# A change to a kernel

A Trainium2 kernel in raw Bass. Each change is traced through the code before it is run; then its result is given, and at the end why.

## The inputs

From the reference program:

~~~python
kernel_name = 'mk_gnn_preln_d2_gnn_r32_5e2086'
~~~

The reference program's inputs, by name, type and shape:

~~~text
x: float32 [3125, 128]
src: int32 [50000]
dst: int32 [50000]
edge_attr_128: float32 [50000, 128]
L0_gnn_W1: float32 [256, 128]
L0_gnn_b1: float32 [128]
L0_gnn_W2: float32 [256, 128]
L0_gnn_b2: float32 [128]
L1_gnn_u: float32 [16, 1]
L1_gnn_W1: float32 [513, 512]
L1_gnn_b1: float32 [512]
L1_gnn_W2: float32 [512, 128]
L1_gnn_b2: float32 [128]
~~~

## The kernel

This version passes the check below. Parts that the changes do not touch are left out, as marked.

~~~python
import concourse.bass as bass
from concourse import mybir
from contextlib import ExitStack
P = 128
N_NODES = 3125
D = 128
HID = 512
N_EDGES = 50000
K = 8
GE = K * P
NG = -(-N_EDGES // GE)
TP = NG * K
E_PAD = TP * P
NJ = -(-N_NODES // P)
N_LAST = N_NODES - (NJ - 1) * P
NPAD = NJ * P
W = 128
EP = N_EDGES // P
E_TAIL = N_EDGES - EP * P
NH = 64
PAD_KEY = NH * NH - 1
PAD_DST = 1 << 20
FMAX = 3.4028234663852886e38
EPS = 1e-5
R_DUMP = E_PAD
R_ZERO = E_PAD + P
HALF = NG // 2
assert NG == 2 * HALF + 1 and EP * P + E_TAIL == N_EDGES and TP - EP == 2
def over_chunks(eng, step):
    step(0, 0, True, False)
    step(0, 1, True, False)
    with eng.Fori(1, HALF) as i:
        step(i, 0, False, False)
        step(i, 1, False, False)
    step(HALF, 0, False, True)
def over_tiles(eng, step):
    step(0, True)
    with eng.Fori(1, NJ) as j:
        step(j, False)
def gnn(nc, x, src, dst, attr, w0a, b0a, w0b, b0b, u, w1, b1, w2, b2, out, table, sorted_rows, flags, running, node_scr):
    fp32, bf16, i32 = mybir.dt.float32, mybir.dt.bfloat16, mybir.dt.int32
    ALU = mybir.AluOpType
    ACT = mybir.ActivationFunctionType
    AX = mybir.AxisListType
    ds = bass.ds
    ctx = ExitStack()
    with ctx:
        def sb(name, shape, dt):
            return ctx.enter_context(nc.sbuf_tensor(name, shape, dt))
        def pb(name, shape, dt):
            return ctx.enter_context(nc.psum_tensor(name, shape, dt))
        def sem(name):
            return ctx.enter_context(nc.semaphore(name))
        def sem2(name):
            return [sem(f"{name}{s}") for s in range(2)]
# ... lines 56 to 58 left out
        accT = sb("accT", [P, NPAD + W], fp32)
# ... lines 60 to 63 left out
        iota_w = sb("iota_w", [P, W], fp32)
        tri = sb("tri", [P, P], fp32)
        ident = sb("ident", [P, P], fp32)
        identb = sb("identb", [P, P], bf16)
        ones = sb("ones", [P, P], fp32)
        zeros = sb("zeros", [P, 448], fp32)
        zerob = sb("zerob", [P, NH], bf16)
        dump_f = sb("dump_f", [P, 32], fp32)
        pdump = sb("pdump", [P, 2], fp32)
        tcol = sb("tcol", [P, TP], fp32)
        attr_sb = [sb(f"attr_sb{s}", [P, K, D], fp32) for s in range(2)]
        sorted_sb = [sb(f"sorted_sb{s}", [P, K, D], fp32) for s in range(2)]
        src_g, dst_g = [attr_sb[s][0:NG, :, :].rearrange("g k f -> g (k f)").bitcast(i32) for s in range(2)]
        srcf_g, dl_g = [sorted_sb[s][0:NG, :, :].rearrange("g k f -> g (k f)") for s in range(2)]
        base_g = sb("base_g", [NG, 1], fp32)
        base_row = sb("base_row", [1, NG], i32)
        src_col = sb("src_col", [P, NG, K], i32)
        dl_col = sb("dl_col", [P, NG, K], fp32)
        src_p = sb("src_p", [P, TP], i32)
        dst_p = sb("dst_p", [P, TP], i32)
        ki = sb("ki", [P, TP], i32)
        s_hi = sb("s_hi", [P, TP], fp32)
        s_lo = sb("s_lo", [P, TP], fp32)
        d_hi = sb("d_hi", [P, TP], fp32)
        d_lo = sb("d_lo", [P, TP], fp32)
        pos_f = sb("pos_f", [P, K], fp32)
        pos = sb("pos", [P, TP], i32)
        w0 = [sb(f"w0_{n}", [P, 2, D], fp32) for n in range(2)]
# ... lines 92 to 96 left out
        u_col = sb("u_col", [P, 1], fp32)
        bias1 = sb("bias1", [P, 4], fp32)
        w2_sb = sb("w2_sb", [P, 4, D], fp32)
        b2_sb = sb("b2_sb", [1, D], fp32)
        idx = [sb(f"idx{s}", [P, K], i32) for s in range(2)]
        rows = [sb(f"rows{s}", [P, K, 3 * D], bf16) for s in range(2)]
        onehot = [sb(f"onehot{s}", [P, K, W], bf16) for s in range(2)]
        oh_shi = [sb(f"oh_shi{s}", [P, K, NH], bf16) for s in range(2)]
        oh_slo = [sb(f"oh_slo{s}", [P, K, NH], bf16) for s in range(2)]
        oh_dhi = [sb(f"oh_dhi{s}", [P, K, NH], bf16) for s in range(2)]
        oh_dlo = [sb(f"oh_dlo{s}", [P, K, NH], bf16) for s in range(2)]
        hiT_f = sb("hiT_f", [NH, K * P], fp32)
        hiT_b = sb("hiT_b", [NH, K * P], bf16)
        same = sb("same", [P, K, P], bf16)
        before = [sb(f"before{s}", [NH, K + 1, NH], fp32) for s in range(2)]
        picked = sb("picked", [P, K, NH], fp32)
        run_sb = [sb(f"run_sb{s}", [P, K, 2 * D], fp32) for s in range(2)]
        gate = [sb(f"gate{s}", [P, 2, K], fp32) for s in range(2)]
        info = sb("info", [NH, 4, NH], fp32)
        incl = sb("incl", [NH, NH], fp32)
        off = sb("off", [NH, 1], fp32)
        info_r = sb("info_r", [32, 4, P], fp32)
        info_n = sb("info_n", [P, 4, 32], fp32)
        has = sb("has", [P, 32], fp32)
        nt1 = sb("nt1", [P, 32], fp32)
        start_idx = sb("start_idx", [P, 32], i32)
# ... lines 123 to 146 left out
        p_agg = [pb(f"p_agg{s}", [P, 512], fp32) for s in range(2)]
        p_pre = pb("p_pre", [P, 512], fp32)
# ... lines 149 to 153 left out
        consts = sem("consts")
# ... lines 155 to 165 left out
        edgesT = sem("edgesT")
# ... lines 167 to 176 left out
        infoT = sem("infoT")
        u_done = sem("u_done")
        idx_ready = sem("idx_ready")
        idx_staged = [sem2(f"idx_staged{n}_") for n in range(3)]
        idx_first = [sem2(f"idx_first{n}_") for n in range(3)]
        rows_in = [sem2(f"rows_in{n}_") for n in range(2)]
        onehot_ready = [sem2(f"onehot_ready{n}_") for n in range(2)]
        summed = [sem2(f"summed{n}_") for n in range(2)]
        added = [sem2(f"added{n}_") for n in range(2)]
        oh_ready = sem("oh_ready")
        pre_done = sem("pre_done")
        hiT_done = sem("hiT_done")
        hiT_ready = sem("hiT_ready")
        before_ready = sem("before_ready")
        eq_done = sem("eq_done")
        same_ready = sem("same_ready")
        rank_done = sem("rank_done")
        picked_ready = sem("picked_ready")
        pos_f_ready = sem("pos_f_ready")
# ... lines 196 to 234 left out
        def node_view(a, j0, j1):
            return a[j0 * P:j1 * P, :].rearrange("(j p) f -> p j f", p=P)
        @block.sync
        def _(sp):
            sp.wait_ge(memsets, 5)
            sp.dma_start(x_sb[:, 0:NJ - 1, :], node_view(x, 0, NJ - 1)).then_inc(x_in, 16)
            sp.dma_start(x_sb[0:N_LAST, NJ - 1, :], x[(NJ - 1) * P:N_NODES, :]).then_inc(x_in, 16)
            full = (NG - 1) * GE
            for t, a in ((dst_g, dst), (src_g, src)):
                sp.dma_start(t[0:NG - 1, :], a[0:full].rearrange("(g e) -> g e", e=GE)).then_inc(e_in, 16)
                sp.dma_start(t[NG - 1:NG, 0:N_EDGES - full], a[full:N_EDGES].rearrange("(o e) -> o e", o=1)).then_inc(e_in, 16)
            for t, a in ((src_p, src), (dst_p, dst)):
                sp.dma_start(t[:, 0:EP], a[0:EP * P].rearrange("(p t) -> p t", p=P)).then_inc(e_in, 16)
                sp.dma_start(t[0:E_TAIL, EP:EP + 1], a[EP * P:N_EDGES].rearrange("(p o) -> p o", o=1)).then_inc(e_in, 16)
            sp.wait_ge(consts, 1)
            sp.dma_start(flags.rearrange("(p c) o -> p (c o)", p=P), zeros[:, 0:424]).then_inc(zero_out, 16)
            sp.dma_start(sorted_rows[N_EDGES:E_PAD, :].rearrange("r f -> (r f)").rearrange("(p c) -> p c", p=P),
# ... lines 252 to 258 left out
            def load_attr(i, s, first, last):
                g = i * 2 + s
                if not first:
                    sp.wait_ge(scattered[s], i * (16 * K))
                if not last:
                    sp.dma_start(attr_sb[s][:, :, :], attr_v[:, ds(g * K, K), :]).then_inc(attr_in[s], 16)
                else:
                    sp.dma_start(attr_sb[s][:, 0:K - 2, :], attr_v[:, EP - K + 2:EP, :]).then_inc(attr_in[s], 16)
                    sp.dma_start(attr_sb[s][0:E_TAIL, K - 2, :], attr[EP * P:N_EDGES, :]).then_inc(attr_in[s], 16)
# ... lines 268 to 272 left out
            def store_run(i, s):
                g = i * 2 + s
                sp.wait_ge(run_done[s], i + 1)
                sp.dma_start(running_v[:, ds(g * K, K), :], run_sb[s][:, :, :]).then_inc(run_out[s], 16)
            def load_sorted(i, s, first, last):
                g = i * 2 + s
                if not first:
                    sp.wait_ge(run_done[s], i)
                sp.dma_start(sorted_sb[s][:, :, :], sorted_v[:, ds(g * K, K), :]).then_inc(sorted_in[s], 16)
                if s == 1:
                    store_run(i, 0)
                elif not first:
                    store_run(i - 1, 1)
            over_chunks(sp, load_sorted)
            store_run(HALF, 0)
            for j in range(NJ):
                n = P if j < NJ - 1 else N_LAST
                sp.wait_ge(y_ready, j + 1)
                sp.dma_start(out[j * P:j * P + n, :], y_sb[0:n, j, :]).then_inc(y_out, 16)
            sp.wait_ge(y_out, 16 * NJ)
        @block.gpsimd
        def _(pool):
            pool.memset(x_sb[:, NJ - 1, :], 0.0).then_inc(memsets, 1)
            pool.memset(src_g, 0).then_inc(memsets, 1)
            pool.memset(dst_g, PAD_DST).then_inc(memsets, 1)
            pool.memset(src_p[:, EP:TP], PAD_KEY).then_inc(memsets, 1)
            pool.memset(dst_p[:, EP:TP], PAD_KEY).then_inc(memsets, 1)
            pool.memset(zeros[:, :], 0.0).then_inc(consts, 1)
            pool.memset(ones[:, :], 1.0).then_inc(consts_a, 1)
            pool.memset(ident[:, :], 0.0).then_inc(consts_a, 1)
            pool.memset(identb[:, :], 0.0).then_inc(consts_a, 1)
            pool.wait_ge(consts_a, 3)
            for m in (ident, identb):
                pool.affine_select(out=m[:, :], in_=m[:, :], compare_op=ALU.not_equal, fill=1.0, base=0,
                                   pattern=[[-1, P]], channel_multiplier=1).then_inc(consts, 1)
            pool.affine_select(out=tri[:, :], in_=ones[:, :], compare_op=ALU.is_gt, fill=0.0, base=0,
                               pattern=[[1, P]], channel_multiplier=-1).then_inc(consts, 1)
            pool.iota(iota_w[:, :], pattern=[[1, W]], base=0, channel_multiplier=0,
                      allow_small_or_imprecise_dtypes=True).then_inc(consts, 1)
            pool.iota(dump_f[:, :], pattern=[[P, 32]], base=E_PAD, channel_multiplier=1,
                      allow_small_or_imprecise_dtypes=True).then_inc(consts, 1)
            pool.iota(pdump[:, 0:1], pattern=[[0, 1]], base=R_DUMP, channel_multiplier=1,
                      allow_small_or_imprecise_dtypes=True).then_inc(consts, 1)
            pool.iota(pdump[:, 1:2], pattern=[[0, 1]], base=-1, channel_multiplier=TP,
                      allow_small_or_imprecise_dtypes=True).then_inc(consts, 1)
            pool.iota(tcol[:, :], pattern=[[1, TP]], base=0, channel_multiplier=0,
                      allow_small_or_imprecise_dtypes=True).then_inc(consts, 1)
            pool.memset(zerob[:, :], 0.0).then_inc(consts, 1)
            pool.memset(accT[:, :], 0.0).then_inc(acc_zero, 1)
            pool.memset(run_sb[1][:, K - 1, 0:D], -FMAX).then_inc(consts, 1)
            pool.memset(run_sb[1][:, K - 1, D:2 * D], 0.0).then_inc(consts, 1)
            def stage(n, i, s, cols, first):
                g = i * 2 + s
                copied = pool.tensor_copy(idx[s][:, :], cols[:, ds(g * K, K)])
                if first:
                    copied.then_inc(idx_first[n][s], 1)
                    pool.wait_ge(idx_first[n][s], 1)
                else:
                    copied.then_inc(idx_staged[n][s], 1)
                    pool.wait_ge(consts, 11)
                    pool.wait_ge(idx_staged[n][s], i)
            src_cols = src_col[:, :, :].rearrange("p g k -> p (g k)")
            def gather(layer):
                def step(i, s, first, last):
                    if not first:
                        pool.wait_ge(acc_zero, 1)
                        pool.wait_ge(summed[layer][s], i)
                    stage(layer, i, s, src_cols, first)
                    for k in range(K):
                        pool.indirect_dma_start(rows[s][:, k, :], None, table[layer][:, :],
                                                bass.IndirectOffsetOnAxis(ap=idx[s][:, k:k + 1], axis=0)
                                                ).then_inc(rows_in[layer][s], 16)
                return step
            pool.wait_ge(edge_cols, 1)
            pool.wait_ge(table_out[0], 32)
            over_chunks(pool, gather(0))
            pool.wait_ge(summed[0][0], HALF + 1)
            pool.wait_ge(summed[0][1], HALF)
            pool.wait_ge(zero_out, 48)
            pool.wait_ge(idx_ready, 2)
            for j in range(NJ):
                pool.indirect_dma_start(flags[:, :], bass.IndirectOffsetOnAxis(ap=start_idx[:, j:j + 1], axis=0),
                                        ones[:, 0:1], None).then_inc(flags_out, 16)
            def scatter(i, s, first, last):
                if not first:
                    pool.wait_ge(acc_zero, 1)
                    pool.wait_ge(scattered[s], i * (16 * K))
                pool.wait_ge(attr_in[s], (i + 2 if last else i + 1) * 16)
                stage(2, i, s, pos, first)
                for k in range(K if not last else K - 1):
                    n = E_TAIL if last and k == K - 2 else P
                    pool.indirect_dma_start(sorted_rows[:, :], bass.IndirectOffsetOnAxis(ap=idx[s][0:n, k:k + 1], axis=0),
                                            attr_sb[s][0:n, k, :], None).then_inc(scattered[s], 16)
            pool.wait_ge(pos_ready, NG)
            over_chunks(pool, scatter)
            pool.wait_ge(scattered[0], 16 * K * (HALF + 1) - 16)
            pool.wait_ge(scattered[1], 16 * K * HALF)
            pool.wait_ge(table_out[1], 32)
            over_chunks(pool, gather(1))
            pool.wait_ge(run_out[0], 16 * (HALF + 1))
            pool.wait_ge(run_out[1], 16 * HALF)
            pool.wait_ge(zero_out, 48)
            pool.wait_ge(idx_ready, 3)
            pool.indirect_dma_start(fix_rows[:, :], None, running[:, :],
                                    bass.IndirectOffsetOnAxis(ap=fix_idx[:, 0:1], axis=0)).then_inc(fix_in, 16)
            pool.wait_ge(fixed_ready, 2)
            pool.indirect_dma_start(running[:, :], bass.IndirectOffsetOnAxis(ap=fix_idx[:, 0:1], axis=0),
                                    fixed[:, :], None).then_inc(fix_out, 16)
            pool.wait_ge(fix_out, 16)
            for j in range(NJ):
                pool.indirect_dma_start(agg[:, j, :], None, running[:, :],
                                        bass.IndirectOffsetOnAxis(ap=last_idx[:, j:j + 1], axis=0)).then_inc(agg_in, 16)
        @block.scalar
        def _(act):
# ... lines 387 to 395 left out
            def write_table(layer):
                act.wait_ge(parts_ready, layer + 1)
                v = parts.rearrange("p j c f -> p j (c f)")
                act.dma_start(node_view(table[layer], 0, NJ - 1), v[:, 0:NJ - 1, :]).then_inc(table_out[layer], 16)
                act.dma_start(table[layer][(NJ - 1) * P:N_NODES, :], v[0:N_LAST, NJ - 1, :]).then_inc(table_out[layer], 16)
            act.wait_ge(var_ready, 1)
            act.activation(stat[:, 2, :], stat[:, 1, :], ACT.Sqrt).then_inc(std_ready, 1)
            write_table(0)
            def rank_copies(i, s, first, last):
                c = i * 2 + s + 1
                act.wait_ge(hiT_done, c)
                if s or not first:
                    act.wait_ge(rank_done, i * 2 + s)
                act.activation(hiT_f[:, :], p_hiT[0:NH, :], ACT.Copy).then_inc(hiT_ready, 1)
                act.activation(hiT_b[:, :], p_hiT[0:NH, :], ACT.Copy).then_inc(hiT_ready, 1)
            over_chunks(act, rank_copies)
            def z_copies(layer):
                def step(j, first):
                    if not first:
                        act.wait_ge(z_done[layer], j)
                    act.activation(t_h[:, :], h_sb[:, ds(j, 1), :].rearrange("p o f -> p (o f)"), ACT.Copy).then_inc(z_h[layer], 1)
                    act.activation(t_acc[:, :], accT[:, ds(j * P, P)], ACT.Copy).then_inc(z_h[layer], 1)
                    act.wait_ge(z_T[layer], j + 1)
                    act.activation(t_hT[:, :], p_misc[:, 0:P], ACT.Copy).then_inc(z_Tc[layer], 1)
                    act.wait_ge(z_mm[layer], j + 1)
                    act.activation(t_z[:, :], p_pre[:, 0:D], ACT.Copy).then_inc(z_c[layer], 1)
                return step
            act.wait_ge(added[0][0], HALF + 1)
            act.wait_ge(added[0][1], HALF)
            over_tiles(act, z_copies(0))
            write_table(1)
            act.wait_ge(added[1][0], HALF + 1)
            act.wait_ge(added[1][1], HALF)
            over_tiles(act, z_copies(1))
            act.wait_ge(var_ready, 2)
            act.activation(stat[:, 2, :], stat[:, 1, :], ACT.Sqrt).then_inc(std_ready, 1)
            act.wait_ge(agg_in, 16 * NJ)
            act.wait_ge(ln2_ready, 1)
            act.wait_ge(idx_ready, 2)
            def mlp(j, first):
                one = ds(j, 1)
                if not first:
# ... lines 438 to 450 left out
        @block.tensor
        def _(pe):
            mm = nc.tensor.matmul
            pe.wait_ge(consts, 11)
            pe.wait_ge(edges_f, 3)
            for k in range(K):
                nc.tensor.transpose(p_misc[:, k * NG:(k + 1) * NG], dl_g[:, k * P:(k + 1) * P], ident[0:NG, 0:NG]).then_inc(edgesT, 1)
            for k in range(K):
                nc.tensor.transpose(p_rank[:, k * NG:(k + 1) * NG], srcf_g[:, k * P:(k + 1) * P], ident[0:NG, 0:NG]).then_inc(edgesT, 1)
            nc.tensor.transpose(p_pre[0:1, 0:NG], base_g[:, :], ident[0:NG, 0:NG]).then_inc(edgesT, 1)
            pe.wait_ge(edge_cols, 1)
            mm(p_rank[0:NH, 0:NH], zerob[:, :], zerob[:, :], start=True, stop=False)
            mm(p_misc[0:NH, 0:NH], zerob[:, :], zerob[:, :], start=True, stop=False)
            def count(i, s, first, last):
                pe.wait_ge(hist_oh[s], (i + 1) * 4)
                for k in range(K):
                    mm(p_rank[0:NH, 0:NH], oh_shi[s][:, k, :], oh_slo[s][:, k, :], start=False, stop=False)
                    n = mm(p_misc[0:NH, 0:NH], oh_dhi[s][:, k, :], oh_dlo[s][:, k, :], start=False, stop=False)
                n.then_inc(hist_used[s], 1)
            over_chunks(pe, count)
            mm(p_rank[0:NH, 0:NH], zerob[:, :], zerob[:, :], start=False, stop=True)
            mm(p_misc[0:NH, 0:NH], zerob[:, :], zerob[:, :], start=False, stop=True).then_inc(hist_done, 1)
            pe.wait_ge(totals, 1)
            mm(p_pre[0:NH, 0:1], tri[0:NH, 0:NH], incl[:, NH - 1:NH], start=True, stop=True).then_inc(offsets, 1)
            pe.wait_ge(w_in, 16 * 10)
            pe.wait_ge(info_in, 16)
            for k in range(4):
                nc.tensor.transpose(p_misc[:, 32 * k:32 * k + 32], info_r[:, k, :], ident[0:32, 0:32]).then_inc(infoT, 1)
            nc.tensor.transpose(p_misc[:, 260:268], w1u_b1[:, :], ident[0:8, 0:8])
            mm(p_misc[:, 256:257], ones[0:1, :], u_sb[:, :], start=True, stop=True).then_inc(u_done, 1)
            pe.wait_ge(idx_ready, 2)
            def sum_rows(layer):
                def step(i, s, first, last):
                    pe.wait_ge(rows_in[layer][s], (i + 1) * (16 * K))
                    pe.wait_ge(onehot_ready[layer][s], i + 1)
                    if not first:
                        pe.wait_ge(added[layer][s], i)
                    for k in range(K):
                        for c in range(3):
                            n = mm(p_agg[s][:, 0:W], rows[s][:, k, c * D:(c + 1) * D], onehot[s][:, k, :],
                                   start=(k == 0 and c == 0), stop=(k == K - 1 and c == 2))
                    n.then_inc(summed[layer][s], 1)
                return step
            def rank(i, s, first, last):
                g1 = i * 2 + s + 1
                pe.wait_ge(oh_ready, g1)
                if s or not first:
                    pe.wait_ge(before_ready, i * 4 + 2 * s)
                for k in range(K):
                    n = mm(p_pre[0:NH, k * NH:K * NH].rearrange("p (t l) -> p t l", l=NH), oh_shi[s][:, k, :],
                           oh_slo[s][:, k:k + 1, :].to_broadcast([P, K - k, NH]), start=(k == 0), stop=(k == K - 1))
                n.then_inc(pre_done, 1)
                if s or not first:
                    pe.wait_ge(consts, 11)
                    pe.wait_ge(hiT_ready, i * 4 + 2 * s)
                for k in range(K):
                    n = nc.tensor.transpose(p_hiT[0:NH, k * P:(k + 1) * P], oh_shi[s][:, k, :], identb[:, :])
                n.then_inc(hiT_done, 1)
                pe.wait_ge(hiT_ready, i * 4 + 2 * s + 2)
                for k in range(K):
                    n = mm(p_eq[:, k * P:(k + 1) * P], hiT_b[:, k * P:(k + 1) * P], hiT_b[:, k * P:(k + 1) * P], start=True, stop=True)
                n.then_inc(eq_done, 1)
                pe.wait_ge(same_ready, g1)
                pe.wait_ge(before_ready, i * 4 + 2 * s + 2)
                for k in range(K):
                    mm(p_rank[:, k * NH:(k + 1) * NH], hiT_f[:, k * P:(k + 1) * P], before[s][:, k, :], start=True, stop=False)
                    n = mm(p_rank[:, k * NH:(k + 1) * NH], same[:, k, :], oh_slo[s][:, k, :], start=False, stop=True)
                n.then_inc(rank_done, 1)
            agg0 = sum_rows(0)
            def both(i, s, first, last):
                rank(i, s, first, last)
                agg0(i, s, first, last)
            over_chunks(pe, both)
            def z_mms(layer):
                def step(j, first):
                    pe.wait_ge(z_h[layer], j * 2 + 2)
                    nc.tensor.transpose(p_misc[:, 0:P], t_h[:, :], ident[:, :]).then_inc(z_T[layer], 1)
                    pe.wait_ge(z_Tc[layer], j + 1)
                    mm(p_pre[:, 0:D], t_hT[:, :], w0[layer][:, 0, :], start=True, stop=False)
                    mm(p_pre[:, 0:D], ones[0:1, :], b0[layer][:, :], start=False, stop=True)
                    mm(p_rank[:, 0:D], t_acc[:, :], w0[layer][:, 1, :], start=True, stop=True).then_inc(z_mm[layer], 1)
                return step
            pe.wait_ge(pos_ready, NG)
            over_tiles(pe, z_mms(0))
            over_chunks(pe, sum_rows(1))
            pe.wait_ge(tails_ready, 2)
            mm(p_misc[:, 0:P], ones[:, :], diag[:, :], start=True, stop=True)
            for c in range(2):
                n = nc.tensor.transpose(p_misc[:, (c + 1) * P:(c + 2) * P], tail[:, c * D:(c + 1) * D], ident[:, :])
            n.then_inc(tailsT, 1)
            pe.wait_ge(carry_ready, 4)
            for c in range(2):
                n = nc.tensor.transpose(p_eq[:, c * P:(c + 1) * P], carry[:, c, 0:P], ident[:, :])
            n.then_inc(carry_back, 1)
            over_tiles(pe, z_mms(1))
            def mlp(j, first):
# ... lines 547 to 557 left out
                for c in range(4):
                    mm(p_pre[:, 0:D], hidT[:, c, :], w2_sb[:, c, :], start=(c == 0), stop=False)
                mm(p_pre[:, 0:D], ones[0:1, :], b2_sb[:, :], start=False, stop=True).then_inc(m_out, 1)
            over_tiles(pe, mlp)
        @block.vector
        def _(v):
            tt, tsc, stt, copy = nc.vector.tensor_tensor, nc.vector.tensor_scalar, nc.vector.scalar_tensor_tensor, nc.vector.tensor_copy
            steps = [0]
            def link(ins):
                steps[0] += 1
                ins.then_inc(dve, 1)
                v.wait_ge(dve, steps[0])
            def bc(a, n):
                return a.unsqueeze(2).to_broadcast([a.shape[0], a.shape[1], n])
            def layernorm_relu(nth):
                link(nc.vector.tensor_reduce(stat[:, 0, :], x_sb[:, :, :], axis=AX.X, op=ALU.add))
                link(tsc(stat[:, 0, :], stat[:, 0, :], 1.0 / D, None, ALU.mult))
                link(tt(h_sb[:, :, :], x_sb[:, :, :], bc(stat[:, 0, :], D), ALU.subtract))
                link(tt(tmp[:, :, :], h_sb[:, :, :], h_sb[:, :, :], ALU.mult))
                link(nc.vector.tensor_reduce(stat[:, 1, :], tmp[:, :, :], axis=AX.X, op=ALU.add))
                tsc(stat[:, 1, :], stat[:, 1, :], 1.0 / D, EPS, ALU.mult, ALU.add).then_inc(var_ready, 1)
                v.wait_ge(std_ready, nth)
                link(nc.vector.reciprocal(stat[:, 3, :], stat[:, 2, :]))
                link(tt(h_sb[:, :, :], h_sb[:, :, :], bc(stat[:, 3, :], D), ALU.mult))
                link(tsc(h_sb[:, :, :], h_sb[:, :, :], 0.0, None, ALU.max))
            def split_parts():
                link(copy(parts[:, :, 0, :], h_sb[:, :, :]))
                link(tt(tmp[:, :, :], h_sb[:, :, :], parts[:, :, 0, :], ALU.subtract))
                link(copy(parts[:, :, 1, :], tmp[:, :, :]))
                link(tt(tmp[:, :, :], tmp[:, :, :], parts[:, :, 1, :], ALU.subtract))
                copy(parts[:, :, 2, :], tmp[:, :, :]).then_inc(parts_ready, 1)
            v.wait_ge(x_in, 32)
            layernorm_relu(1)
            split_parts()
            v.wait_ge(e_in, 16 * 8)
            link(copy(dl_g, dst_g))
            link(nc.vector.tensor_reduce(base_g[:, :], dl_g, axis=AX.X, op=ALU.min))
            v.wait_ge(dve, steps[0])
            copy(srcf_g, src_g).then_inc(edges_f, 1)
            tsc(dl_g, dl_g, base_g[:, 0:1], None, ALU.subtract).then_inc(edges_f, 2)
            for key, hi, lo in ((src_p, s_hi, s_lo), (dst_p, d_hi, d_lo)):
                link(tsc(ki[:, :], key[:, :], 6, None, ALU.arith_shift_right))
                link(copy(hi[:, :], ki[:, :]))
                link(tsc(ki[:, :], key[:, :], NH - 1, None, ALU.bitwise_and))
                link(copy(lo[:, :], ki[:, :]))
            v.wait_ge(edgesT, 2 * K + 1)
            link(copy(dl_col[:, :, :], p_misc[:, 0:TP].rearrange("p (k g) -> p g k", g=NG)))
            link(copy(base_row[:, :], p_pre[0:1, 0:NG]))
            copy(src_col[:, :, :], p_rank[:, 0:TP].rearrange("p (k g) -> p g k", g=NG)).then_inc(edge_cols, 1)
            v.wait_ge(consts, 11)
            def which(dst_t, keys, g, n):
                return tt(dst_t[:, :, :], bc(keys[:, ds(g * K, K)], n),
                          iota_w[:, 0:n].unsqueeze(1).to_broadcast([P, K, n]), ALU.is_equal)
            def count(i, s, first, last):
                g = i * 2 + s
                if not first:
                    v.wait_ge(hist_used[s], i)
                which(oh_shi[s], s_hi, g, NH).then_inc(hist_oh[s], 1)
                which(oh_slo[s], s_lo, g, NH).then_inc(hist_oh[s], 1)
                which(oh_dhi[s], d_hi, g, NH).then_inc(hist_oh[s], 1)
                which(oh_dlo[s], d_lo, g, NH).then_inc(hist_oh[s], 1)
            over_chunks(v, count)
            v.wait_ge(hist_done, 1)
            link(copy(info[:, 1, :], p_rank[0:NH, 0:NH]))
            link(copy(info[:, 3, :], p_misc[0:NH, 0:NH]))
            nc.vector.tensor_tensor_scan(incl[:, :], ones[0:NH, 0:NH], info[:, 1, :], 0.0, ALU.mult, ALU.add).then_inc(totals, 1)
            v.wait_ge(offsets, 1)
            link(copy(off[:, :], p_pre[0:NH, 0:1]))
            link(tsc(incl[:, :], incl[:, :], off[:, 0:1], None, ALU.add))
            link(tt(info[:, 0, :], incl[:, :], info[:, 1, :], ALU.subtract))
            link(tsc(info[:, 2, :], incl[:, :], -1.0, None, ALU.add))
            copy(before[1][:, K, :], info[:, 0, :]).then_inc(info_ready, 1)
            v.wait_ge(infoT, 4)
            v.wait_ge(u_done, 1)
# ... lines 632 to 638 left out
            link(tt(nt1[:, :], nt1[:, :], has[:, :], ALU.mult))
            tt(start_idx[:, :], nt1[:, :], dump_f[:, :], ALU.add).then_inc(idx_ready, 1)
            v.wait_ge(idx_ready, 1)
            link(stt(nt1[:, :], info_n[:, 2, :], -float(R_ZERO), has[:, :], ALU.add, ALU.mult))
# ... lines 643 to 645 left out
            link(tsc(nt1[:, :], info_n[:, 1, :], 1.0, None, ALU.max))
            nc.vector.reciprocal(rcnt[:, :], nt1[:, :]).then_inc(idx_ready, 1)
            dl_cols = dl_col[:, :, :].rearrange("p g k -> p (g k)")
            def make_onehot(layer, i, s, first):
                if not first:
                    v.wait_ge(summed[layer][s], i)
                which(onehot[s], dl_cols, i * 2 + s, W).then_inc(onehot_ready[layer][s], 1)
            def add_sum(layer, i, s, very_first=False):
                v.wait_ge(summed[layer][s], i + 1)
                if s == 1:
                    v.wait_ge(added[layer][0], i + 1)
                elif not very_first:
                    v.wait_ge(added[layer][1], i)
                w = v.value_load(base_row[0:1, ds(i * 2 + s, 1)], min_val=0, max_val=NPAD)
                tt(accT[:, ds(w, W)], accT[:, ds(w, W)], p_agg[s][:, 0:W], ALU.add).then_inc(added[layer][s], 1)
            def add_before(layer, i, s, first):
                if s == 1:
                    add_sum(layer, i, 0, first)
                elif not first:
                    add_sum(layer, i - 1, 1)
            def rank(i, s, first, last):
                g = i * 2 + s
                if not first:
                    v.wait_ge(rank_done, i * 2 + s - 1)
                link2 = which(oh_shi[s], s_hi, g, NH)
                which(oh_slo[s], s_lo, g, NH).then_inc(oh_ready, 1)
                v.wait_ge(pre_done, i * 2 + s + 1)
                if s or not first:
                    v.wait_ge(before_ready, i * 4 + 2 * s)
                carried = before[1 - s][:, K:K + 1, :]
                copy(before[s][:, 0:1, :], carried).then_inc(before_ready, 1)
                tt(before[s][:, 1:K + 1, :], p_pre[0:NH, :].rearrange("p (t l) -> p t l", l=NH),
                   carried.to_broadcast([NH, K, NH]), ALU.add).then_inc(before_ready, 1)
                v.wait_ge(eq_done, i * 2 + s + 1)
                tt(same[:, :, :], p_eq[:, :].rearrange("p (k e) -> p k e", e=P),
                   tri[:, :].unsqueeze(1).to_broadcast([P, K, P]), ALU.mult).then_inc(same_ready, 1)
                v.wait_ge(rank_done, i * 2 + s + 1)
                tt(picked[:, :, :], p_rank[:, :].rearrange("p (k l) -> p k l", l=NH), oh_slo[s][:, :, :],
                   ALU.mult).then_inc(picked_ready, 1)
                v.wait_ge(picked_ready, i * 2 + s + 1)
                nc.vector.tensor_reduce(pos_f[:, :], picked[:, :, :], axis=AX.X, op=ALU.add).then_inc(pos_f_ready, 1)
                v.wait_ge(acc_zero, 1)
                v.wait_ge(pos_f_ready, i * 2 + s + 1)
                copy(pos[:, ds(g * K, K)], pos_f[:, :]).then_inc(pos_ready, 1)
            v.wait_ge(acc_zero, 1)
            def both(i, s, first, last):
                make_onehot(0, i, s, first)
                rank(i, s, first, last)
                add_before(0, i, s, first)
            over_chunks(v, both)
            add_sum(0, HALF, 0)
            def z_finish(layer):
                def step(j, first):
                    v.wait_ge(z_c[layer], j + 1)
                    stt(h_sb[:, ds(j, 1), :].rearrange("p o f -> p (o f)"), p_rank[:, 0:D], rdeg[:, ds(j, 1)], t_z[:, :],
                        ALU.mult, ALU.add).then_inc(z_done[layer], 1)
                return step
            over_tiles(v, z_finish(0))
            v.wait_ge(z_done[0], NJ)
            link(nc.vector.memset(accT[:, :], 0.0))
            link(tsc(h_sb[:, :, :], h_sb[:, :, :], 0.0, None, ALU.max))
# ... lines 707 to 722 left out
            link(tt(fix_idx[:, :], fix_f[:, 3:4], pdump[:, 0:1], ALU.add))
            nc.vector.memset(fix_f[:, 0:1], 0.0).then_inc(idx_ready, 1)
            per = 2 * K
            def run(i, s, first, last):
                g = i * 2 + s
                for c in range(2):
                    copy(gate[s][:, c, :], keep[:, c, ds(g * K, K)]).then_inc(gate_ready, 1)
                v.wait_ge(sorted_in[s], (i + 1) * 16)
                if not first:
                    v.wait_ge(run_out[s], i * 16)
                v.wait_ge(gate_ready, i * 4 + 2 * s + 2)
                for k in range(K):
                    old = run_sb[s][:, k - 1, :] if k else run_sb[1 - s][:, K - 1, :]
                    for c, (o0, o1) in enumerate(((ALU.min, ALU.max), (ALU.mult, ALU.add))):
                        if k or s or not first:
                            v.wait_ge(run_step, i * (2 * per) + s * per + 2 * k + c - 1)
                        n = stt(run_sb[s][:, k, c * D:(c + 1) * D], old[:, c * D:(c + 1) * D],
                                gate[s][:, c, k:k + 1], sorted_sb[s][:, k, :], o0, o1).then_inc(run_step, 1)
                v.wait_ge(run_step, i * (2 * per) + s * per + per)
                copy(gate[s][:, 0, 0:1], gate[s][:, 0, 1:2]).then_inc(run_done[s], 1)
            def both2(i, s, first, last):
                make_onehot(1, i, s, first)
                run(i, s, first, last)
                add_before(1, i, s, first)
            over_chunks(v, both2)
            copy(tail[:, :], run_sb[0][:, K - 1, :]).then_inc(tails_ready, 2)
            v.wait_ge(tailsT, 1)
            link(tsc(whole_row[:, 0, :], p_misc[:, 0:P], 2.0, -1.0, ALU.mult, ALU.add))
            link(tsc(whole_row[:, 0, :], whole_row[:, 0, :], FMAX, None, ALU.mult))
            link(copy(whole_row[:, 1, :], p_misc[:, 0:P]))
            nc.vector.memset(carry[:, 0, 0:1], -FMAX).then_inc(carry_ready, 1)
            nc.vector.memset(carry[:, 1, 0:1], 0.0).then_inc(carry_ready, 1)
            nc.vector.tensor_tensor_scan(carry[:, 0, 1:P + 1], whole_row[:, 0, :], p_misc[:, P:2 * P], -FMAX, ALU.min, ALU.max).then_inc(carry_ready, 1)
            nc.vector.tensor_tensor_scan(carry[:, 1, 1:P + 1], whole_row[:, 1, :], p_misc[:, 2 * P:3 * P], 0.0, ALU.mult, ALU.add).then_inc(carry_ready, 1)
            v.wait_ge(fix_in, 16)
            v.wait_ge(carry_back, 1)
            tt(fixed[:, 0:D], fix_rows[:, 0:D], p_eq[:, 0:D], ALU.max).then_inc(fixed_ready, 1)
            tt(fixed[:, D:2 * D], fix_rows[:, D:2 * D], p_eq[:, D:2 * D], ALU.add).then_inc(fixed_ready, 1)
            add_sum(1, HALF, 0)
            over_tiles(v, z_finish(1))
            v.wait_ge(z_done[1], NJ)
            link(tsc(h_sb[:, :, :], h_sb[:, :, :], 0.0, None, ALU.max))
            link(tt(x_sb[:, :, :], x_sb[:, :, :], h_sb[:, :, :], ALU.add))
            layernorm_relu(2)
            tt(x_sb[:, :, :], x_sb[:, :, :], h_sb[:, :, :], ALU.add).then_inc(ln2_ready, 1)
            v.wait_ge(ln2_ready, 1)
            def finish(j, first):
                v.wait_ge(m_out, j + 1)
                tt(y_sb[:, ds(j, 1), :].rearrange("p o f -> p (o f)"), p_pre[:, 0:D],
                   x_sb[:, ds(j, 1), :].rearrange("p o f -> p (o f)"), ALU.add).then_inc(y_ready, 1)
            over_tiles(v, finish)
_INS = ["x", "src", "dst", "edge_attr_128", "L0_gnn_W1", "L0_gnn_b1", "L0_gnn_W2", "L0_gnn_b2",
        "L1_gnn_u", "L1_gnn_W1", "L1_gnn_b1", "L1_gnn_W2", "L1_gnn_b2"]
def kernel(**inputs):
# ... lines 777 to 782 left out
    for name in _INS:
        a = np.ascontiguousarray(inputs[name])
        arrays[f"in_{name}"] = a
        args.append(nc.dram_tensor(f"in_{name}", a.shape, mb.dt.from_np(a.dtype), kind="ExternalInput").ap())
    args.append(nc.dram_tensor("out_x", (N_NODES, D), mb.dt.float32, kind="ExternalOutput").ap())
    f32, b16 = mb.dt.float32, mb.dt.bfloat16
    table = [nc.dram_tensor(f"table{n}", (N_NODES, 3 * D), b16).ap() for n in range(2)]
    sorted_rows = nc.dram_tensor("sorted_rows", (E_PAD, D), f32).ap()
    flags = nc.dram_tensor("flags", (E_PAD + 4096, 1), f32).ap()
    running = nc.dram_tensor("running", (R_ZERO + 1, 2 * D), f32).ap()
    node_scr = nc.dram_tensor("node_scr", (4, NH * NH), f32).ap()
# ... lines 794 to 797 left out
~~~

## The check

Each version is built for the chip and then run in the instruction-level simulator with its race detector on. The run must end, and the outputs must be finite and agree with the reference within bounds. A version can fail by a data race, a semaphore race, a deadlock, NaN or inf, wrong values, a read of memory that it has not written, or a refusal by the build. The simulator fills memory that was never written with NaN and refuses most reads of bytes that still belong to an earlier tile.

## Change 1, to the kernel above

~~~diff
--- before.py
+++ after.py
@@ -71,6 +71,7 @@
         dump_f = sb("dump_f", [P, 32], fp32)
         pdump = sb("pdump", [P, 2], fp32)
         tcol = sb("tcol", [P, TP], fp32)
+        run_sb0, run_sb1 = [sb(f"run_sb{s}", [P, K, 2 * D], fp32) for s in range(2)]
         attr_sb = [sb(f"attr_sb{s}", [P, K, D], fp32) for s in range(2)]
         sorted_sb = [sb(f"sorted_sb{s}", [P, K, D], fp32) for s in range(2)]
         src_g, dst_g = [attr_sb[s][0:NG, :, :].rearrange("g k f -> g (k f)").bitcast(i32) for s in range(2)]
@@ -79,6 +80,12 @@
         base_row = sb("base_row", [1, NG], i32)
         src_col = sb("src_col", [P, NG, K], i32)
         dl_col = sb("dl_col", [P, NG, K], fp32)
+        far_col = sb("far_col", [P, NG, K], fp32)
+        far_g = run_sb0[0:NG, 0:K // 2, :].rearrange("g k f -> g (k f)")
+        any_g = sb("any_g", [NG, 1], fp32)
+        any_row = sb("any_row", [1, NG], fp32)
+        any_far = sb("any_far", [1, 1], i32)
+        far_key = sb("far_key", [P, K], fp32)
         src_p = sb("src_p", [P, TP], i32)
         dst_p = sb("dst_p", [P, TP], i32)
         ki = sb("ki", [P, TP], i32)
@@ -103,14 +110,14 @@
         onehot = [sb(f"onehot{s}", [P, K, W], bf16) for s in range(2)]
         oh_shi = [sb(f"oh_shi{s}", [P, K, NH], bf16) for s in range(2)]
         oh_slo = [sb(f"oh_slo{s}", [P, K, NH], bf16) for s in range(2)]
-        oh_dhi = [sb(f"oh_dhi{s}", [P, K, NH], bf16) for s in range(2)]
-        oh_dlo = [sb(f"oh_dlo{s}", [P, K, NH], bf16) for s in range(2)]
+        oh_dhi = [run_sb0[:, 4 + s, :].bitcast(bf16).rearrange("p (k l) -> p k l", k=K) for s in range(2)]
+        oh_dlo = [run_sb0[:, 6 + s, :].bitcast(bf16).rearrange("p (k l) -> p k l", k=K) for s in range(2)]
         hiT_f = sb("hiT_f", [NH, K * P], fp32)
         hiT_b = sb("hiT_b", [NH, K * P], bf16)
         same = sb("same", [P, K, P], bf16)
         before = [sb(f"before{s}", [NH, K + 1, NH], fp32) for s in range(2)]
         picked = sb("picked", [P, K, NH], fp32)
-        run_sb = [sb(f"run_sb{s}", [P, K, 2 * D], fp32) for s in range(2)]
+        run_sb = [run_sb0, run_sb1]
         gate = [sb(f"gate{s}", [P, 2, K], fp32) for s in range(2)]
         info = sb("info", [NH, 4, NH], fp32)
         incl = sb("incl", [NH, NH], fp32)
@@ -183,6 +190,14 @@
         onehot_ready = [sem2(f"onehot_ready{n}_") for n in range(2)]
         summed = [sem2(f"summed{n}_") for n in range(2)]
         added = [sem2(f"added{n}_") for n in range(2)]
+        sums_ready = [sem("sums_ready0"), sem("sums_ready1")]
+        far_free = [sem("far_free0"), sem("far_free1")]
+        far_staged = [sem("far_staged0"), sem("far_staged1")]
+        far_rows = [sem("far_rows0"), sem("far_rows1")]
+        far_key_ready = [sem("far_key_ready0"), sem("far_key_ready1")]
+        far_onehot = [sem("far_onehot0"), sem("far_onehot1")]
+        far_summed = [sem("far_summed0"), sem("far_summed1")]
+        far_added = [sem("far_added0"), sem("far_added1")]
         oh_ready = sem("oh_ready")
         pre_done = sem("pre_done")
         hiT_done = sem("hiT_done")
@@ -343,9 +358,23 @@
                                                 bass.IndirectOffsetOnAxis(ap=idx[s][:, k:k + 1], axis=0)
                                                 ).then_inc(rows_in[layer][s], 16)
                 return step
+            def gather_again(layer):
+                pool.wait_ge(far_free[layer], 1)
+                with pool.If(pool.value_load(any_far[0:1, 0:1]) > 0):
+                    with pool.Fori(1, NG + 1) as g1:
+                        pool.wait_ge(consts, 11)
+                        pool.wait_ge(far_free[layer], g1)
+                        pool.tensor_copy(idx[0][:, :], src_cols[:, ds((g1 - 1) * K, K)]).then_inc(far_staged[layer], 1)
+                        pool.wait_ge(consts, 11)
+                        pool.wait_ge(far_staged[layer], g1)
+                        for k in range(K):
+                            pool.indirect_dma_start(rows[0][:, k, :], None, table[layer][:, :],
+                                                    bass.IndirectOffsetOnAxis(ap=idx[0][:, k:k + 1], axis=0)
+                                                    ).then_inc(far_rows[layer], 16)
             pool.wait_ge(edge_cols, 1)
             pool.wait_ge(table_out[0], 32)
             over_chunks(pool, gather(0))
+            gather_again(0)
             pool.wait_ge(summed[0][0], HALF + 1)
             pool.wait_ge(summed[0][1], HALF)
             pool.wait_ge(zero_out, 48)
@@ -369,6 +398,7 @@
             pool.wait_ge(scattered[1], 16 * K * HALF)
             pool.wait_ge(table_out[1], 32)
             over_chunks(pool, gather(1))
+            gather_again(1)
             pool.wait_ge(run_out[0], 16 * (HALF + 1))
             pool.wait_ge(run_out[1], 16 * HALF)
             pool.wait_ge(zero_out, 48)
@@ -420,12 +450,10 @@
                     act.wait_ge(z_mm[layer], j + 1)
                     act.activation(t_z[:, :], p_pre[:, 0:D], ACT.Copy).then_inc(z_c[layer], 1)
                 return step
-            act.wait_ge(added[0][0], HALF + 1)
-            act.wait_ge(added[0][1], HALF)
+            act.wait_ge(sums_ready[0], 1)
             over_tiles(act, z_copies(0))
             write_table(1)
-            act.wait_ge(added[1][0], HALF + 1)
-            act.wait_ge(added[1][1], HALF)
+            act.wait_ge(sums_ready[1], 1)
             over_tiles(act, z_copies(1))
             act.wait_ge(var_ready, 2)
             act.activation(stat[:, 2, :], stat[:, 1, :], ACT.Sqrt).then_inc(std_ready, 1)
@@ -457,6 +485,9 @@
                 nc.tensor.transpose(p_misc[:, k * NG:(k + 1) * NG], dl_g[:, k * P:(k + 1) * P], ident[0:NG, 0:NG]).then_inc(edgesT, 1)
             for k in range(K):
                 nc.tensor.transpose(p_rank[:, k * NG:(k + 1) * NG], srcf_g[:, k * P:(k + 1) * P], ident[0:NG, 0:NG]).then_inc(edgesT, 1)
+            for k in range(K):
+                nc.tensor.transpose(p_agg[0][:, k * NG:(k + 1) * NG], far_g[:, k * P:(k + 1) * P], ident[0:NG, 0:NG]).then_inc(edgesT, 1)
+            nc.tensor.transpose(p_pre[0:1, 64:64 + NG], any_g[:, :], ident[0:NG, 0:NG]).then_inc(edgesT, 1)
             nc.tensor.transpose(p_pre[0:1, 0:NG], base_g[:, :], ident[0:NG, 0:NG]).then_inc(edgesT, 1)
             pe.wait_ge(edge_cols, 1)
             mm(p_rank[0:NH, 0:NH], zerob[:, :], zerob[:, :], start=True, stop=False)
@@ -516,6 +547,18 @@
                     mm(p_rank[:, k * NH:(k + 1) * NH], hiT_f[:, k * P:(k + 1) * P], before[s][:, k, :], start=True, stop=False)
                     n = mm(p_rank[:, k * NH:(k + 1) * NH], same[:, k, :], oh_slo[s][:, k, :], start=False, stop=True)
                 n.then_inc(rank_done, 1)
+            def sum_far(layer):
+                pe.wait_ge(far_free[layer], 1)
+                with pe.If(pe.value_load(any_far[0:1, 0:1]) > 0):
+                    with pe.Fori(1, NG + 1) as g1:
+                        pe.wait_ge(far_rows[layer], g1 * (16 * K))
+                        with pe.Fori(1, NJ + 1) as c1:
+                            pe.wait_ge(far_onehot[layer], (g1 - 1) * NJ + c1)
+                            for k in range(K):
+                                for c in range(3):
+                                    n = mm(p_agg[0][:, 0:W], rows[0][:, k, c * D:(c + 1) * D], onehot[0][:, k, :],
+                                           start=(k == 0 and c == 0), stop=(k == K - 1 and c == 2))
+                            n.then_inc(far_summed[layer], 1)
             agg0 = sum_rows(0)
             def both(i, s, first, last):
                 rank(i, s, first, last)
@@ -530,9 +573,11 @@
                     mm(p_pre[:, 0:D], ones[0:1, :], b0[layer][:, :], start=False, stop=True)
                     mm(p_rank[:, 0:D], t_acc[:, :], w0[layer][:, 1, :], start=True, stop=True).then_inc(z_mm[layer], 1)
                 return step
+            sum_far(0)
             pe.wait_ge(pos_ready, NG)
             over_tiles(pe, z_mms(0))
             over_chunks(pe, sum_rows(1))
+            sum_far(1)
             pe.wait_ge(tails_ready, 2)
             mm(p_misc[:, 0:P], ones[:, :], diag[:, :], start=True, stop=True)
             for c in range(2):
@@ -592,15 +637,21 @@
             v.wait_ge(e_in, 16 * 8)
             link(copy(dl_g, dst_g))
             link(nc.vector.tensor_reduce(base_g[:, :], dl_g, axis=AX.X, op=ALU.min))
-            v.wait_ge(dve, steps[0])
             copy(srcf_g, src_g).then_inc(edges_f, 1)
+            link(tsc(far_g, dl_g, base_g[:, 0:1], float(W), ALU.subtract, ALU.is_lt))
+            link(stt(far_g, far_g, float(PAD_DST), dl_g, ALU.mult, ALU.add))
+            link(nc.vector.tensor_reduce(any_g[:, :], far_g, axis=AX.X, op=ALU.min))
+            link(tsc(any_g[:, :], any_g[:, :], float(NPAD), None, ALU.is_lt))
             tsc(dl_g, dl_g, base_g[:, 0:1], None, ALU.subtract).then_inc(edges_f, 2)
             for key, hi, lo in ((src_p, s_hi, s_lo), (dst_p, d_hi, d_lo)):
                 link(tsc(ki[:, :], key[:, :], 6, None, ALU.arith_shift_right))
                 link(copy(hi[:, :], ki[:, :]))
                 link(tsc(ki[:, :], key[:, :], NH - 1, None, ALU.bitwise_and))
                 link(copy(lo[:, :], ki[:, :]))
-            v.wait_ge(edgesT, 2 * K + 1)
+            v.wait_ge(edgesT, 3 * K + 2)
+            link(copy(far_col[:, :, :], p_agg[0][:, 0:TP].rearrange("p (k g) -> p g k", g=NG)))
+            link(nc.vector.tensor_reduce(any_row[:, 0:1], p_pre[0:1, 64:64 + NG], axis=AX.X, op=ALU.max))
+            link(copy(any_far[:, :], any_row[:, 0:1]))
             link(copy(dl_col[:, :, :], p_misc[:, 0:TP].rearrange("p (k g) -> p g k", g=NG)))
             link(copy(base_row[:, :], p_pre[0:1, 0:NG]))
             copy(src_col[:, :, :], p_rank[:, 0:TP].rearrange("p (k g) -> p g k", g=NG)).then_inc(edge_cols, 1)
@@ -692,8 +743,32 @@
                 make_onehot(0, i, s, first)
                 rank(i, s, first, last)
                 add_before(0, i, s, first)
+            def add_far(layer):
+                v.wait_ge(added[layer][0], HALF + 1)
+                nc.vector.memset(far_key[:, :], 0.0).then_inc(far_free[layer], 1)
+                v.wait_ge(far_free[layer], 1)
+                with v.If(v.value_load(any_far[0:1, 0:1]) > 0):
+                    with v.Fori(1, NG + 1) as g1:
+                        v.wait_ge(far_free[layer], g1)
+                        copy(far_key[:, :], far_col[:, :, :].rearrange("p g k -> p (g k)")[:, ds((g1 - 1) * K, K)]
+                             ).then_inc(far_key_ready[layer], 1)
+                        with v.Fori(1, NJ + 1) as c1:
+                            n = (g1 - 1) * NJ + c1
+                            v.wait_ge(far_key_ready[layer], n + g1 - 1)
+                            tt(onehot[0][:, :, :], bc(far_key[:, :], W), iota_w[:, :].unsqueeze(1).to_broadcast([P, K, W]),
+                               ALU.is_equal).then_inc(far_onehot[layer], 1)
+                            v.wait_ge(far_onehot[layer], n)
+                            tsc(far_key[:, :], far_key[:, :], -float(W), None, ALU.add).then_inc(far_key_ready[layer], 1)
+                            v.wait_ge(far_summed[layer], n)
+                            acc = accT[:, ds((c1 - 1) * W, W)]
+                            tt(acc, acc, p_agg[0][:, 0:W], ALU.add).then_inc(far_added[layer], 1)
+                            v.wait_ge(far_added[layer], n)
+                        v.wait_ge(far_key_ready[layer], g1 * (NJ + 1))
+                        nc.vector.memset(any_row[:, 1:2], 0.0).then_inc(far_free[layer], 1)
+                nc.vector.memset(any_row[:, 2:3], 0.0).then_inc(sums_ready[layer], 1)
             over_chunks(v, both)
             add_sum(0, HALF, 0)
+            add_far(0)
             def z_finish(layer):
                 def step(j, first):
                     v.wait_ge(z_c[layer], j + 1)
@@ -759,6 +834,7 @@
             tt(fixed[:, 0:D], fix_rows[:, 0:D], p_eq[:, 0:D], ALU.max).then_inc(fixed_ready, 1)
             tt(fixed[:, D:2 * D], fix_rows[:, D:2 * D], p_eq[:, D:2 * D], ALU.add).then_inc(fixed_ready, 1)
             add_sum(1, HALF, 0)
+            add_far(1)
             over_tiles(v, z_finish(1))
             v.wait_ge(z_done[1], NJ)
             link(tsc(h_sb[:, :, :], h_sb[:, :, :], 0.0, None, ALU.max))
~~~

### Trace

1. The diff, in order.
   - `run_sb0, run_sb1` are allocated earlier. New buffers: `far_col`, `any_g`, `any_row`, `any_far`, `far_key`. `far_g` is a view of `run_sb0` rows 0..3.
   - `oh_dhi`, `oh_dlo` become bf16 views of `run_sb0` rows 4..7; `run_sb` is the list of the two early tensors.
   - Eight semaphore pairs: `sums_ready`, `far_free`, `far_staged`, `far_rows`, `far_key_ready`, `far_onehot`, `far_summed`, `far_added`.
   - Pool: `gather_again(0)` and `gather_again(1)`, each after its `gather` chunks.
   - Act: the `added` waits become `sums_ready[layer]` waits.
   - PE: K transposes of `far_g` into `p_agg[0]`, one of `any_g` into `p_pre[0:1, 64:113]`; `sum_far(0)` and `sum_far(1)`.
   - Vector: one `dve` wait removed, far computation added, `edgesT` wait becomes `3 * K + 2`, three reads added; `add_far(0)` and `add_far(1)`.

2. Sizes. N_EDGES = 50000 and GE = 1024 give NG = 49, HALF = 24, TP = 392, NJ = 25, NPAD = 3200. `far_g` is 49 partitions of 4 * 256 = 1024 fp32, equal to `dl_g`. `run_sb0[:, 4 + s, :]` is 256 fp32, or 512 bf16, equal to K * NH = 8 * 64. Rows 4, 5, 6, 7 hold the four one-hots and do not meet rows 0..3. Four old buffers of 1024 bytes go, and `far_col` adds 1568 bytes, so SBUF use shrinks.

3. Does the alias in `run_sb0` collide with running values? PE reads `far_g` before `edgesT` reaches 26, and Vector waits for that. PE reads `oh_dhi` in `count`, and Vector waits `hist_done`, whose matmul follows all of them in order. `run` writes `run_sb[0]` only in `both2`. Pool's memsets touch `run_sb[1]` only. The views are closed.

4. The removed `v.wait_ge(dve, steps[0])` repeats the wait that the preceding `link` has just made, so nothing is lost. The new chain is `link(tsc(far_g...))`, `link(stt(far_g...))`, `link` of the min into `any_g`, and `link` of the compare. All finish before `tsc(dl_g...).then_inc(edges_f, 2)`. With the 1 from `srcf_g`, `edges_f` reaches PE's 3 only after both. `far_g` is written in full: all 49 rows and 1024 columns come from `dl_g`.

5. The values. A near edge gets PAD_DST + dst and a far edge keeps dst. A pad has difference above 128 and stays 2^20. `any_g` is therefore 1 only where a far node below 3200 exists. The reads of p_agg, p_pre, p_misc and p_rank wait for `edgesT` of 8 + 8 + 8 + 1 + 1 = 26 = 3K + 2. The transposes into `p_agg[0]` cover 392 of 512 columns. The two into `p_pre` occupy columns 64..112 and 0..48; by the Trainium skill's PSUM page a first-matmul flag clears bits and not data, so the first survives the second. `any_far` is written under `link` before `edge_cols`. This part holds.

6. Layer 0, pool side: `gather_again(0)` first executes `pool.wait_ge(far_free[0], 1)`, outside the `If`. The increment is the `far_key` memset in `add_far(0)`, after `over_chunks(v, both)` and `add_sum(0, HALF, 0)`. Does Vector need a later pool instruction to get there? It needs `acc_zero` (pool did it at the start), `rows_in[0]` (all 49 chunks already issued by `gather(0)`), `pre_done`, `rank_done` and `summed` from PE. None comes from pool's flags or scatter.

7. Layer 0, PE side: `sum_far(0)` stands after `over_chunks(pe, both)`, before `pos_ready`. Vector's `add_far(0)` waits `added[0][0]` of 25, fed by PE's 25th slot-0 chunk, already issued. `far_free[0]` becomes 1 and all engines proceed. Act receives `sums_ready[0]` from the closing memset; `add_sum(0, 24, 0)` waited `added[0][1]` of 24 and `add_far` waited `added[0][0]` of 25, so both old act conditions are included. Layer 0 closes.

8. Within a taken branch: trip g1 = 1 waits `far_free` of 1; c1 = 1 waits `far_key_ready` of 1 + 1 - 1 = 1, and c1 = 25 waits for 25. At the end, g1 * 26 = 26 equals one copy plus 25 subtracts. For g1 = 2, c1 = 1, the wait is 26 + 1 = 27, which is 26 plus the second copy. The last trip needs 49 * 26 = 1274, also reached. `far_onehot` and `far_summed` run to 1225. Counts agree whether or not the data takes the branch.

9. Layer 1, pool side. After `over_chunks(pool, gather(1))` pool runs `gather_again(1)`, beginning with `pool.wait_ge(far_free[1], 1)`. Only later come the `run_out` waits and the DMA into `fix_rows` with `.then_inc(fix_in, 16)`. Where is the first increment of `far_free[1]`? In `add_far(1)`, which Vector reaches after `over_chunks(v, both2)`, the `tail` copy, `v.wait_ge(tailsT, 1)`, the carry scans, `v.wait_ge(fix_in, 16)`, `v.wait_ge(carry_back, 1)`, the two `fixed` operations and `add_sum(1, HALF, 0)`. So Vector needs `fix_in` of 16 before it can raise `far_free[1]`, and pool needs `far_free[1]` before it can issue the DMA that raises `fix_in`. That is a cycle.

10. Layer 1, PE side. `sum_far(1)` executes `pe.wait_ge(far_free[1], 1)` before `pe.wait_ge(tails_ready, 2)` and the transposes that end in `n.then_inc(tailsT, 1)`. Vector stops at `v.wait_ge(tailsT, 1)`, long before `add_far(1)`. Could another instruction supply `tailsT` or `far_free[1]`? The printed code has one producer for the former. For the latter, the only others are the `any_row` memsets inside the same `add_far(1)`. So Vector waits on PE, and PE waits on Vector, independent of the data, since both waits precede their `If`. This cycle is met first.

11. The other engines do not release it. Act waits at `sums_ready[1]`, which follows in `add_far(1)`. Sync can finish `store_run(HALF, 0)` and then waits on `y_ready`. The left-out lines of `kernel` and of the semaphore setup do not reorder these streams.

12. Weighing: buffers, counts and layer 0 hold. The fault forecast is a certain hang on every schedule after the layer 1 chunks: Vector at `tailsT`, PE and pool at `far_free[1]`. The second cycle through `fix_in` would remain even without the first. No earlier race or refusal was found.

Verdict before the run: it deadlocks (chance of passing: 2 in 100).

### Result

The version deadlocked.

~~~text
DeadlockException: Deadlock detected!
simulate(): machine quiescent with 16 timeline(s) still parked — deadlock:
  core 0 I-1099: parked on SemWait { wait: SyncWait { sync_type: semaphore, id: 159, ant_name: Some("sums_ready1"), wait_mode: sem_ge_imm, wait_value: Some(1), wait_reg: None }, receive_overhead_ns: 8 }
  core 0 I-169: parked on SemWait { wait: SyncWait { sync_type: semaphore, id: 228, ant_name: Some("y_ready"), wait_mode: sem_ge_imm, wait_value: Some(1), wait_reg: None }, receive_overhead_ns: 0 }
  core 0 I-1945: parked on SemWait { wait: SyncWait { sync_type: semaphore, id: 161, ant_name: Some("far_free1"), wait_mode: sem_ge_imm, wait_value: Some(1), wait_reg: None }, receive_overhead_ns: 12 }
  core 0 I-3025: parked on SemWait { wait: SyncWait { sync_type: semaphore, id: 201, ant_name: Some("tailsT"), wait_mode: sem_ge_imm, wait_value: Some(1), wait_reg: None }, receive_overhead_ns: 7 }
[cut]
~~~

## Trying a fix

Step 10 found the cycle met first: the message parks I-1945 on far_free1 and I-3025 on tailsT, each wanting 1, with sums_ready1 and y_ready behind them. Step 9's fix_in cycle needs mending too. The message is cut after these four of 16 timelines.

~~~diff
--- before.py
+++ after.py
@@ -399,5 +399,4 @@
             pool.wait_ge(table_out[1], 32)
             over_chunks(pool, gather(1))
-            gather_again(1)
             pool.wait_ge(run_out[0], 16 * (HALF + 1))
             pool.wait_ge(run_out[1], 16 * HALF)
@@ -410,4 +409,5 @@
                                     fixed[:, :], None).then_inc(fix_out, 16)
             pool.wait_ge(fix_out, 16)
+            gather_again(1)
             for j in range(NJ):
                 pool.indirect_dma_start(agg[:, j, :], None, running[:, :],
@@ -578,5 +578,4 @@
             over_tiles(pe, z_mms(0))
             over_chunks(pe, sum_rows(1))
-            sum_far(1)
             pe.wait_ge(tails_ready, 2)
             mm(p_misc[:, 0:P], ones[:, :], diag[:, :], start=True, stop=True)
@@ -588,4 +587,5 @@
                 n = nc.tensor.transpose(p_eq[:, c * P:(c + 1) * P], carry[:, c, 0:P], ident[:, :])
             n.then_inc(carry_back, 1)
+            sum_far(1)
             over_tiles(pe, z_mms(1))
             def mlp(j, first):
~~~

PE now raises tailsT and carry_back, and pool raises fix_in, before either waits for far_free[1]. Vector supplies fixed_ready before add_far(1), so no cycle returns. Without the branch, each stream regains the order of the passing kernel. The calls still precede z_mms(1) and the agg gathers, and no count or buffer changes. The left-out lines and late faults hidden by the hang are the remaining risk, judged small. Chance of passing: 88 in 100.

The patched version passed the check.

The run confirms that both circles are gone and that nothing they hid fails this check; the patched version was not run on a chip. The patch cures the fault: `far_free[1]` is now awaited behind the increments Vector needs. The far sums stay in both layers. The `agg` gathers now wait for `far_free[1]` whether or not the branch is taken, and in a taken branch they follow the far gathers. By the code, moving `add_sum(1, HALF, 0)` and `add_far(1)` together to before `v.wait_ge(tailsT, 1)` would also open both circles; `add_far(1)` alone cannot move, since its wait for `added[1][0]` needs that `add_sum` ahead of it. Neither move was tested alone, nor is the branch shown taken.

## Why change 1 failed

The rule is that each engine runs its own instruction stream in order, so a wait blocks the increments behind it. Before the change, PE and Pool had no wait for the end of Vector's layer 1 sums ahead of `tailsT` and `fix_in`. A chip would hang too: the Trainium skill's page on debugging hangs lists unsatisfiable semaphore waits as a cause.

The trace in hindsight. The forecast of a deadlock was right, and steps 9 and 10 decided it. The counts stand: 26 for `edgesT`, 25 and 24 for the slots, 1274 and 1225 in the branch. Step 9's second circle through `fix_in` is real in the code; the patched version moves Pool's call as well as PE's and has neither circle. Step 11's remark that the left-out lines "do not reorder these streams" and step 6's "None comes from pool's flags or scatter" rest partly on unprinted lines. The run got past layer 0, which supports steps 6 and 7; no run shows whether the `any_far` branch was taken, so step 8 stays untested.

To carry over. When a change adds a handshake to several raw engine streams, list for each new wait the first increment that meets it and every wait ahead of that increment in its own stream, and follow each of those waits in the same way. Do this for each call site, since the same helper closed in layer 0 and deadlocked in layer 1.
